# A change to a kernel

A Trainium2 kernel in raw Bass. Each change is traced through the code before it is run; then its result is given, and at the end why.

## The inputs

From the reference program:

~~~python
kernel_name = 'mk_xattn_ffn_d4_seqx_r8_0f51ea'
~~~

The reference program's inputs, by name, type and shape:

~~~text
x: float32 [32, 64, 128]
ctx_1024: float32 [32, 64, 128]
mask_BxS2_bf1: bool [32, 64]
mask_BxSxS2_bk0: bool [32, 64, 64]
L0_xattn_Wq: float32 [128, 128]
L0_xattn_bq: float32 [128]
L0_xattn_Wk: float32 [128, 128]
L0_xattn_bk: float32 [128]
L0_xattn_Wv: float32 [128, 128]
L0_xattn_bv: float32 [128]
L0_xattn_Wo: float32 [128, 128]
L0_xattn_bo: float32 [128]
L0_ffn_w1: float32 [128, 512]
L0_ffn_b1: float32 [512]
L0_ffn_w2: float32 [512, 128]
L0_ffn_b2: float32 [128]
L1_xattn_ln_gamma: float32 [128]
L1_xattn_ln_beta: float32 [128]
L1_xattn_w_q: float32 [128, 1024]
L1_xattn_w_kv: float32 [128, 2048]
L1_xattn_w_out: float32 [1024, 128]
L1_xattn_b_out: float32 [128]
L1_xattn_gate: float32 [1]
L1_ffn_router_w: float32 [128, 14]
L1_ffn_router_b: float32 [14]
L1_ffn_shared_w1: float32 [2, 128, 128]
L1_ffn_shared_b1: float32 [2, 128]
L1_ffn_shared_w2: float32 [2, 128, 128]
L1_ffn_shared_b2: float32 [2, 128]
L1_ffn_routed_w1: float32 [14, 128, 128]
L1_ffn_routed_b1: float32 [14, 128]
L1_ffn_routed_w2: float32 [14, 128, 128]
L1_ffn_routed_b2: float32 [14, 128]
L2_xattn_Wg: float32 [128, 8]
L2_xattn_bg: float32 [8]
L2_xattn_W1: float32 [8, 128, 512]
L2_xattn_b1: float32 [8, 512]
L2_xattn_W2: float32 [8, 512, 128]
L2_xattn_b2: float32 [8, 128]
L2_ffn_w_router: float32 [8, 128]
L2_ffn_w_gate: float32 [8, 352, 128]
L2_ffn_w_up: float32 [8, 352, 128]
L2_ffn_w_down: float32 [8, 128, 352]
L3_xattn_Wq: float32 [128, 128]
L3_xattn_Wk: float32 [128, 128]
L3_xattn_Wv: float32 [128, 128]
L3_xattn_Wo: float32 [128, 128]
L3_ffn_w_gate: float32 [384, 128]
L3_ffn_w_up: float32 [384, 128]
L3_ffn_w_down: float32 [128, 384]
~~~

## The kernel

This version passes the check below. Parts that the changes do not touch are left out, as marked.

~~~python
from contextlib import ExitStack
import concourse.bass as bass
from concourse import mybir
ALU = mybir.AluOpType
ACT = mybir.ActivationFunctionType
F32 = mybir.dt.float32
F32R = mybir.dt.float32r
U8 = mybir.dt.uint8
U32, I32 = mybir.dt.uint32, mybir.dt.int32
AX = mybir.AxisListType.X
P = 128
B, S, D = 32, 64, 128
TOK = B * S
NT = TOK // P
GT = 4
NG = NT // GT
GW = GT * P
H = 16
HP = H // 2
TILE = P
NTILE = 2 * TOK // TILE + 7
NB = NTILE + 1
CH = 8
NCH = 2 * NT // CH
EPS = 1e-5
NEG = -1.0e30
ROUND = 1.5 * 2.0 ** 23
def live(t):
    return not isinstance(t, int) or 0 <= t < NT
def past(t, k):
    return not isinstance(t, int) or t >= k
def before_end(t, k):
    return not isinstance(t, int) or t < NT - k
def pipeline(eng, step, lo, hi, end, first=0):
    for n in range(first, lo):
        step(n, n % 2)
    with eng.Fori(lo, hi - 1, 2) as i:
        step(i, lo % 2)
        step(i + 1, (lo + 1) % 2)
    for n in range(hi, end):
        step(n, n % 2)
class Layer:
    def __init__(self):
        self.tensor = self.vector = self.scalar = self.gpsimd = self.sync = None
        self.done = None
def tile_of(x, t):
    return x[:, bass.ds(t, 1), :].rearrange("p a d -> p (a d)")
def columns(x, t, n):
# ... lines 49 to 54 stand in the diff
    def __call__(self, n):
        return self.sem, self.base + n
CONTINUED = {"routed_hidden_in_psum": "hidden_in_psum", "routed_hidden": "h_ready", "routed_y_in_psum": "y_in_psum",
             "routed_weights_high": "w_high_ready", "routed_weights_split": "w_split", "routed_combined": "combined",
             "routed_rows_turned": "xnT_in_psum", "routed_rows_split": "xnT_ready", "routed_y": "on_ready",
             "x_max": "x1_ready", "rows_max": "mx_ready", "rows_turned": "sm_ready", "one_max": "rc_ready",
             "max_spread": "tmp_ready", "scale_set": "gates_chain", "inv_set": "logits_ready",
             "by_gated_set": "logits_in_psum", "o_inverse": "x_plus_norm", "gate_up_in_psum": "routed_rows_high",
             "gate_up_here": "routed_silu", "gate_up_max": "routed_w_turned"}
class Shared:
    def __init__(self, nc, ctx):
        self.nc, self.ctx, self.counted = nc, ctx, {}
    def sb(self, name, shape, dt=F32):
        return self.ctx.enter_context(self.nc.sbuf_tensor(name, shape, dt))
    def ps(self, name, shape, dt=F32):
        return self.ctx.enter_context(self.nc.psum_tensor(name, shape, dt))
    def sem(self, name):
        return self.ctx.enter_context(self.nc.semaphore(name))
    def counted_semaphore(self, name, total):
        if not total:
            return Signal(None, 0)
        name = CONTINUED.get(name, name)
        sem, base = self.counted.get(name) or (self.sem(name), 0)
        self.counted[name] = (sem, base + total)
        return Signal(sem, base)
class Norm:
    def __init__(self, sh, sb, tag, m, kind="norm"):
        self.st, self.mv = sb(f"{tag}_stats", [P, 2, 6]), sb(f"{tag}_meanvar", [P, 2, 2])
        self.ve, self.rs = sb(f"{tag}_vareps", [P, 2, 1]), sb(f"{tag}_rstd", [P, 2, 1])
        self.stats_chain = sh.counted_semaphore(f"{kind}_stats_chain", 2 * NT)
        self.var_ready = sh.counted_semaphore(f"{kind}_var_ready", NT)
        self.rstd_ready = sh.counted_semaphore(f"{kind}_rstd_ready", NT)
        self.nhalf, self.passed = m.nhalf, m.passed
    def stats(self, dve, x, t, p):
        if past(t, 2):
            dve.wait_ge(*self.rstd_ready(t - 1))
        dve.bn_stats(self.st[:, p, :], x).then_inc(self.stats_chain.sem, 1)
        dve.wait_ge(*self.stats_chain(2 * t + 1))
        apart(dve, self)
        dve.bn_aggr(self.mv[:, p, :], self.st[:, p, :]).then_inc(self.stats_chain.sem, 1)
        dve.wait_ge(*self.stats_chain(2 * t + 2))
        dve.tensor_scalar(self.ve[:, p, :], self.mv[:, p, 1:2], EPS, None, ALU.add).then_inc(self.var_ready.sem, 1)
    def rstd(self, pool, t, p, applied):
        pool.wait_ge(*self.var_ready(t + 1))
        if past(t, 2):
            pool.wait_ge(*applied(t - 1))
        pool.tensor_tensor(self.rs[:, p, :], self.ve[:, p, :], self.nhalf[:, :], ALU.pow).then_inc(self.rstd_ready.sem, 1)
    def apply(self, dve, out, x, t, p):
        dve.wait_ge(*self.rstd_ready(t + 1))
        return dve.tensor_scalar(out, x, self.mv[:, p, 0:1], self.rs[:, p, 0:1], ALU.subtract, ALU.mult)
class NormAll:
    def __init__(self, sh, m, split):
        self.seen = sh.counted_semaphore("all_stats", NT)
        self.aggregated = sh.counted_semaphore("all_aggregated", NT)
        self.var_ready = sh.counted_semaphore("all_var_ready", NG)
        self.rstd_ready = sh.counted_semaphore("all_rstd_ready", NG)
        self.xn_ready = sh.counted_semaphore("all_xn_ready", NG)
        self.xnT_ps = sh.counted_semaphore("all_xnT_in_psum", NG)
        self.xnT_ready = sh.counted_semaphore("all_xnT_ready", NG)
        self.split_ready = sh.counted_semaphore("all_xnT_split", NG if split else 0)
        self.m, self.split = m, split
        self.bank = m.banks[0]
        self.route = None
    def tile_stats(self, dve, t):
        out = self.m.stats[:, bass.ds(t, 1), :].rearrange("p o s -> p (o s)")
        dve.bn_stats(out, tile_of(self.m.X, t)).then_inc(self.seen.sem, 1)
    def stats(self, dve, g, seen=False):
        m = self.m
        ts = slice(g * GT, (g + 1) * GT)
        if not seen:
            for t in range(g * GT, (g + 1) * GT):
                self.tile_stats(dve, t)
        self.aggregate(dve, g)
    def aggregate(self, dve, g):
        m = self.m
        ts = slice(g * GT, (g + 1) * GT)
        dve.wait_ge(*self.seen(g * GT + GT))
        for t in range(g * GT, (g + 1) * GT):
            dve.bn_aggr(m.meanvar[:, t, :], m.stats[:, t, :]).then_inc(self.aggregated.sem, 1)
        dve.wait_ge(*self.aggregated(g * GT + GT))
# ... lines 135 to 149 left out
    def turn(self, pe, g):
# ... lines 151 to 153 left out
        for i in range(GT):
            tr = pe.transpose(self.bank[:, i * P:(i + 1) * P], self.m.xn[:, g * GT + i, :], self.m.ident[:, :])
        tr.then_inc(self.xnT_ps.sem, 1)
    def evacuate(self, act, g):
        act.wait_ge(*self.xnT_ps(g + 1))
        cols = slice(g * GW, (g + 1) * GW)
# ... lines 160 to 162 left out
    def low_part(self, pool, g):
        pool.wait_ge(*self.xnT_ready(g + 1))
        cols = slice(g * GW, (g + 1) * GW)
        hi, lo = self.split
        pool.tensor_tensor(lo[:, cols], self.m.XNT[:, cols], hi[:, cols], ALU.subtract).then_inc(self.split_ready.sem, 1)
def small_head_attention(sh, m, tag, start, w, bias):
# ... lines 169 to 172 left out
    with ExitStack() as scope:
        def sb(name, shape, dt=F32):
            return scope.enter_context(nc.sbuf_tensor(f"{tag}_{name}", shape, dt))
# ... lines 176 to 189 left out
    J0, J1 = m.banks[0], m.banks[1]
# ... lines 191 to 197 left out
    k_ps, k_ready, kexp_ready = signal("k_in_psum", NT), signal("k_ready", NT), signal("kexp_ready", NT)
# ... lines 199 to 207 left out
    def tensor(pe):
        m.begin(pe, start)
        pe.wait_ge(*m.weights0)
        def turn_x(t, p):
# ... lines 212 to 214 left out
            else:
                pe.wait_ge(*k_ready(1))
            pe.transpose(J0[:, 0:P], xn[:, p, :], m.ident[:, :]).then_inc(xnT_ps.sem, 1)
# ... lines 218 to 229 left out
        def keys(t, p):
            if past(t, 1):
                pe.wait_ge(*xnT_ready(t))
            pe.matmul(J0[:, 0:P], w["k"], columns(m.ctxT, t, P), start=True, stop=True).then_inc(k_ps.sem, 1)
        wv = w["v"].rearrange("p (c u d) -> p c u d", u=2, d=dh)
        def values(t, p):
# ... lines 236 to 238 left out
            for b in range(2):
                for u in range(2):
                    mm = pe.matmul(J1[u * S:(u + 1) * S, b * S:(b + 1) * S], ctx1[:, p, b * S:(b + 1) * S],
                                   wv[:, :, u, :], start=True, stop=True)
            mm.then_inc(v_ps.sem, 1)
        def turn_probs(t, p):
# ... lines 245 to 247 left out
            for c in range(HP):
                tr = pe.transpose(pP[:, c // 4, c % 4 * P:c % 4 * P + P],
                                  prob[:, p, 2 * c:2 * c + 2, :].rearrange("p h k -> p (h k)"), m.ident[:, :])
                if c % 4 == 3:
                    tr.then_inc(probT_ps.sem, 1)
        def turn_out(t, p):
# ... lines 254 to 256 left out
            pe.transpose(J2[:, 0:P], on[:, p, :], m.ident[:, :]).then_inc(oT_ps.sem, 1)
        def queries(t, p, last=False):
            pe.wait_ge(*xnT_ready(t + 1))
            if not last:
                pe.wait_ge(*k_ready(t + 2))
# ... lines 262 to 297 left out
    def scalar(act):
# ... lines 299 to 305 left out
        def values(t, p):
# ... lines 307 to 311 left out
            for u in range(2):
                rows = slice(u * S, (u + 1) * S)
                act.activation(vbd[rows, p, :, u::2, 0:dh], J1[rows, 0:P].rearrange("p (b c d) -> p b c d", b=2, d=dh),
                               ACT.Copy).then_inc(v_ready.sem, 1)
        def step(n, p):
# ... lines 317 to 322 left out
            if live(n):
# ... lines 324 to 326 left out
                evac(kT[:, p, :], J0[:, 0:P], k_ps, t + 1, k_ready, bias["k"])
# ... lines 328 to 351 left out
    def gpsimd(pool):
# ... lines 353 to 359 left out
        def step(n, p):
            if live(n + 1):
                norm.rstd(pool, n + 1, 1 - p, xn_ready)
            if live(n):
                t = n
                pool.wait_ge(*k_ready(t + 1))
# ... lines 366 to 375 left out
                pool.tensor_copy(ctx1[:, p, :], columns(m.ctxT, t, P)).then_inc(ctx1_ready.sem, 1)
# ... lines 377 to 430 left out
class AheadOfAttention:
    def __init__(self, sh, m, w, store):
# ... lines 433 to 435 left out
        self.k_ps, self.k_ready = sh.counted_semaphore("k_in_psum", NG), sh.counted_semaphore("k_ready", NG)
        self.v_ps, self.v_ready = sh.counted_semaphore("v_in_psum", NG), sh.counted_semaphore("v_ready", NG)
    def keys(self, pe):
        m = self.m
        pe.wait_ge(*m.turns.ready(3 * m.turns.E))
        for g in range(NG):
            pe.matmul(m.banks[2 + g], self.w["k"], m.ctxT[:, g * GW:(g + 1) * GW], start=True, stop=True
                      ).then_inc(self.k_ps.sem, 1)
    def keep_keys(self, act):
        for g in range(NG):
            act.wait_ge(*self.k_ps(g + 1))
            act.activation(self.kT[:, g * GW:(g + 1) * GW], self.m.banks[2 + g], ACT.Copy).then_inc(self.k_ready.sem, 1)
    def values(self, pe):
        m = self.m
        wv = self.w["v"].rearrange("p (c u d) -> p c u d", u=2, d=D // H)
        for g in range(NG):
# ... lines 452 to 455 left out
            for i in range(GT):
                for b in range(2):
                    at = (g * GT + i) * P + b * S
                    for u in range(2):
                        mm = pe.matmul(m.banks[6 + g % 2][u * S:(u + 1) * S, i * P + b * S:i * P + (b + 1) * S],
                                       m.ctxT[:, at:at + S], wv[:, :, u, :], start=True, stop=True)
# ... lines 462 to 467 left out
def prepared_attention(sh, m, tag, masks, w, ahead):
# ... lines 469 to 472 left out
    with ExitStack() as scope:
        def sb(name, shape, dt=F32):
            return scope.enter_context(nc.sbuf_tensor(f"{tag}_{name}", shape, dt))
# ... lines 476 to 486 left out
    L.norm = norm
    pS, pP, pO, J2 = (m.pair0, m.wide[0]), m.wide[1], m.banks[6], m.banks[7]
    free = m.all_written["E3"]
    signal = sh.counted_semaphore
    vones = signal("vones_set", 5)
    q_ps, q_all = signal("q_in_psum", NG), signal("q_ready", NG)
    qT_ready, kexp_ready, vbd_ready = signal("ctx1_ready", NT), signal("kexp_ready", NT), signal("vbd_filled", 2 * NT)
    scores_ready, mx_ready, sub_ready = signal("scores_ready", NT), signal("max_chain", NT), signal("sub_ready", NT)
    prob_ready, probT_ps, probT_ready = signal("prob_ready", NT), signal("probT_in_psum", 2 * NT), signal("probT_ready", 2 * NT)
    o_ps, rc_chain, on_ready = signal("o_in_psum", NT), signal("rc_chain", 2 * NT), signal("on_ready", NT)
    oT_ps, oT_ready, out_ps = signal("oT_in_psum", NT), signal("oT_ready", NT), signal("out_in_psum", NT)
    x_done = signal("x_done", NT)
    L.done = x_done(NT)
    LO, HI, END = 7, NT - 1, NT + 5
    def tensor(pe):
        pe.wait_ge(*free)
        pe.wait_ge(*masks)
        def queries(g):
            norm.turn(pe, g)
            pe.wait_ge(*norm.xnT_ready(g + 1))
            if g >= 2:
                pe.wait_ge(*q_all(g - 1))
            pe.matmul(m.banks[6 + g % 2], w["q"], m.XNT[:, g * GW:(g + 1) * GW], start=True, stop=True
                      ).then_inc(q_ps.sem, 1)
        def scores(t, p):
            pe.wait_ge(*qT_ready(t + 1))
            pe.wait_ge(*kexp_ready(t + 1))
            if past(t, 2):
                pe.wait_ge(*sub_ready(t - 1))
            apart(pe, m)
            for u in range(2):
                pe.matmul(pS[p][:, u, :].rearrange("p (h k) -> p h k", k=S), m.hidden_square[:, :],
                          m.hidden_keys[:, bass.ds(t, 1), :].broadcast_to([P, HP, S]), start=True, stop=False,
                          skip_group_check=True)
            for b in range(2):
                for u in range(2):
                    rows = slice(u * S, (u + 1) * S)
                    mm = pe.matmul(pS[p][b * S:(b + 1) * S, u, :], qT[rows, p, b * S:(b + 1) * S],
                                   kexp[rows, p, b].rearrange("p h k -> p (h k)"), start=False, stop=True,
                                   skip_group_check=True)
            mm.then_inc(scores_ready.sem, 1)
        def turn_out(t, p):
            pe.wait_ge(*on_ready(t + 1))
            if past(t, 1):
                pe.wait_ge(*oT_ready(t))
            pe.transpose(J2[:, 0:P], on[:, p, :], m.ident[:, :]).then_inc(oT_ps.sem, 1)
        def weigh_values(t, p):
            pe.wait_ge(*probT_ready(2 * t + 2))
            pe.wait_ge(*vbd_ready(2 * t + 2))
            if past(t, 1):
                pe.wait_ge(*on_ready(t))
            for c in range(HP):
                for b in range(2):
                    mm = pe.matmul(pO[b * S:(b + 1) * S, c * 18:c * 18 + 18], probT[:, p, c, b * S:(b + 1) * S],
                                   vbd[:, p, b, 2 * c:2 * c + 2, :].rearrange("p h d -> p (h d)"),
                                   start=True, stop=True)
            mm.then_inc(o_ps.sem, 1)
        def project(t, p):
            pe.wait_ge(*oT_ready(t + 1))
            if past(t, 1):
                pe.wait_ge(*x_done(t))
            pe.matmul(J2[:, P:2 * P], oT[:, p, :], w["o"], start=True, stop=True).then_inc(out_ps.sem, 1)
        def turn_probs(t, p):
            pe.wait_ge(*prob_ready(t + 1))
            if past(t, 1):
                pe.wait_ge(*probT_ready(2 * t))
            for c in range(HP):
                tr = pe.transpose(pP[:, c // 4, c % 4 * P:c % 4 * P + P],
                                  prob[:, p, 2 * c:2 * c + 2, :].rearrange("p h k -> p (h k)"), m.ident[:, :])
                if c % 4 == 3:
                    tr.then_inc(probT_ps.sem, 1)
        def step(n, p):
            q = 1 - p
            if live(n):
                scores(n, p)
            if live(n - 3):
                turn_out(n - 3, q)
            if live(n - 2):
                weigh_values(n - 2, p)
            if live(n - 3):
# ... lines 567 to 573 stand in the diff
        scores(1, 1)
        queries(3)
        pe.wait_ge(*q_all(NG))
        turn_probs(0, 0)
        pipeline(pe, step, LO, HI, END, 2)
    def scalar(act):
        def queries(g):
            norm.evacuate(act, g)
            act.wait_ge(*q_ps(g + 1))
            act.activation(m.XNT[:, g * GW:(g + 1) * GW], m.banks[6 + g % 2], ACT.Copy).then_inc(q_all.sem, 1)
        def values(t, p):
            if past(t, 2):
                act.wait_ge(*o_ps(t - 1))
            for u in range(2):
                rows = slice(u * S, (u + 1) * S)
                act.activation(vbd[rows, p, :, u::2, 0:dh],
                               ahead.v[rows, bass.ds(t, 1), :, :].rearrange("p o b (c d) -> p (o b) c d", d=dh),
                               ACT.Copy).then_inc(vbd_ready.sem, 1)
        def exps(t, p):
            act.wait_ge(*sub_ready(t + 1))
            pr = prob[:, p].rearrange("p h k -> p (h k)")
            act.activation(pr, pr, ACT.Exp, scale=scale).then_inc(prob_ready.sem, 1)
        def step(n, p):
            q = 1 - p
            if live(n - 3):
                t = n - 3
                act.wait_ge(*oT_ps(t + 1))
                if past(t, 2):
                    act.wait_ge(*out_ps(t - 1))
                act.activation(oT[:, q, :], J2[:, 0:P], ACT.Copy).then_inc(oT_ready.sem, 1)
            if live(n - 1):
                values(n - 1, q)
            if live(n - 1):
                t = n - 1
                if past(t, 2):
                    act.wait_ge(*o_ps(t - 1))
                for half in range(2):
                    act.wait_ge(*probT_ps(2 * t + half + 1))
                    act.activation(probT[:, q, 4 * half:4 * half + 4, :].rearrange("p c q -> p (c q)"), pP[:, half, :],
                                   ACT.Copy).then_inc(probT_ready.sem, 1)
            if live(n):
                exps(n, p)
        for g in range(3):
            queries(g)
        act.wait_ge(*vones(5))
        exps(0, 0)
        queries(3)
        pipeline(act, step, LO, HI, END, 1)
    def gpsimd(pool):
        pool.wait_ge(*free)
        pool.memset(vbd[:, :, :, :, :].rearrange("p a b h d -> p (a b h d)"), 0.0).then_inc(vones.sem, 1)
        for u in range(2):
            for a in range(2):
                pool.wait_ge(*vones(1 + 2 * u + a))
                pool.memset(vbd[u * S:(u + 1) * S, a, :, u::2, dh:dh + 1], 1.0).then_inc(vones.sem, 1)
        pool.wait_ge(*vones(5))
        pool.wait_ge(*ahead.k_ready(NG))
        def spread_keys(t, p):
            if past(t, 2):
                pool.wait_ge(*scores_ready(t - 1))
            for b in range(2):
                kk = ahead.kT[:, bass.ds(t * P + b * S, S)].rearrange("p (o k) -> p o k", o=1)
                ke = pool.tensor_tensor(kexp[:, p, b], kk.broadcast_to([P, HP, S]),
                                        m.hmask[:, :].rearrange("p (h o) -> p h o", o=1).broadcast_to([P, HP, S]),
                                        ALU.mult)
            ke.then_inc(kexp_ready.sem, 1)
        def queries(t, p):
            pool.wait_ge(*q_all(t // GT + 1 if isinstance(t, int) and t < LO else NG))
            pool.tensor_copy(qT[:, p, :], columns(m.XNT, t, P)).then_inc(qT_ready.sem, 1)
        def step(n, p):
            if live(n):
                spread_keys(n, p)
                queries(n, p)
        for t in range(2):
            spread_keys(t, t)
        for g in range(3):
            norm.rstd(pool, g)
        for t in range(2):
            queries(t, t)
        norm.rstd(pool, 3)
# ... lines 654 to 660 left out
        after = m.norm_after[tag]
# ... lines 662 to 701 left out
def wide_head_attention(sh, m, tag, start, w):
# ... lines 703 to 706 left out
    with ExitStack() as scope:
        def sb(name, shape, dt=F32):
            return scope.enter_context(nc.sbuf_tensor(f"{tag}_{name}", shape, dt))
# ... lines 710 to 726 left out
    J0, J1 = m.banks[0], m.banks[1]
# ... lines 728 to 737 left out
    k_ps, k_ready = signal("k_in_psum", 2 * NT), signal("k_ready", 2 * NT)
# ... lines 739 to 750 left out
    def tensor(pe):
        m.begin(pe, start)
        pe.wait_ge(*m.dispatch.owner_ready(1))
        def keys(t, p):
            for j in range(2):
                if past(t, 1):
                    pe.wait_ge(*q_ready(2 * t - 1 + j))
                for c in range(4):
                    cc = 4 * j + c
                    mm = pe.matmul((J1, J0)[j][:, c * P:(c + 1) * P], w["k"][:, cc * P:(cc + 1) * P],
                                   columns(m.ctxT, t, P), start=True, stop=True)
                mm.then_inc(k_ps.sem, 1)
        def values(t, p):
            pe.wait_ge(*ctx1_ready(t + 1))
            wv = w["v"].rearrange("p (c u d) -> p c u d", u=2, d=dh)
            for b in range(2):
                if before_end(t, 2):
                    pe.wait_ge(*k_ready(2 * t + b + 5))
# ... lines 769 to 772 left out
                for u in range(2):
                    mm = pe.matmul((J1, J0)[b][u * S:(u + 1) * S, :], ctx1[:, p, b * S:(b + 1) * S], wv[:, :, u, :],
                                   start=True, stop=True)
                mm.then_inc(v_ps.sem, 1)
        def turn_x(t, p):
# ... lines 778 to 780 left out
            else:
                pe.wait_ge(*k_ready(2 * t + 2))
            pe.transpose(J0[:, 0:P], xn[:, p, :], m.ident[:, :]).then_inc(xnT_ps.sem, 1)
        def queries(t, p):
            pe.wait_ge(*xnT_ready(t + 1))
            for j in range(2):
                if j == 0:
                    if past(t, 2):
                        pe.wait_ge(*v_ready(2 * t - 3))
                    else:
                        pe.wait_ge(*k_ready(2 * t + 1))
                for c in range(4):
                    cc = 4 * j + c
                    mm = pe.matmul((J1, J0)[j][:, c * P:(c + 1) * P], w["q"][:, cc * P:(cc + 1) * P], xnT[:, p, :],
                                   start=True, stop=True)
                mm.then_inc(q_ps.sem, 1)
        def scores(t, p):
            pe.wait_ge(*q_ready(2 * t + 2))
            pe.wait_ge(*k_ready(2 * t + 2))
# ... lines 800 to 809 left out
        def turn_probs(t, p):
# ... lines 811 to 815 left out
            for c in range(HP):
                tr = pe.transpose(pP[:, c // 4, c % 4 * P:c % 4 * P + P],
                                  prob[:, p, 2 * c:2 * c + 2, :].rearrange("p h k -> p (h k)"), m.ident[:, :])
# ... lines 819 to 833 left out
        def turn_out(t, p):
# ... lines 835 to 839 left out
            for c in range(HP):
                tr = pe.transpose(pP[:, c // 4, c % 4 * P:c % 4 * P + P], on[:, p, c * P:(c + 1) * P], m.ident[:, :])
# ... lines 842 to 874 left out
    def scalar(act):
        m.begin(act, start)
        def step(n, p):
# ... lines 878 to 893 left out
            if live(n - 1):
# ... lines 895 to 897 left out
                for j in range(2):
                    act.wait_ge(*q_ps(2 * t + j + 1))
                    act.activation(qT[:, q, 4 * j:4 * j + 4, :].rearrange("p c q -> p (c q)"), (J1, J0)[j],
# ... lines 901 to 909 left out
            if live(n):
# ... lines 911 to 913 left out
                for j in range(2):
                    act.wait_ge(*k_ps(2 * t + j + 1))
                    act.activation(kT[:, p, 4 * j:4 * j + 4].rearrange("p c b k -> p (c b k)"), (J1, J0)[j],
                                   ACT.Copy).then_inc(k_ready.sem, 1)
# ... lines 918 to 924 left out
    def gpsimd(pool):
        m.begin(pool, start)
        def context(t, p):
            if past(t, 2):
                pool.wait_ge(*v_ps(2 * t - 2))
            pool.tensor_copy(ctx1[:, p, :], columns(m.ctxT, t, P)).then_inc(ctx1_ready.sem, 1)
# ... lines 931 to 945 left out
    def vector(dve):
        m.begin(dve, start)
        def step(n, p):
# ... lines 949 to 992 left out
            if live(n - 2):
# ... lines 994 to 996 left out
                for b in range(2):
                    dve.wait_ge(*v_ps(2 * t + b + 1))
                    dve.tensor_copy(v[:, p, b].rearrange("p c d -> p (c d)"), (J1, J0)[b]).then_inc(v_ready.sem, 1)
# ... lines 1000 to 1011 left out
def experts(sh, m, tag, start, spec):
    nc = sh.nc
    E, C, gated, router, ER = spec["E"], spec["C"], spec.get("gated"), spec.get("router"), spec.get("ER", 0)
# ... lines 1015 to 1019 left out
    with ExitStack() as scope:
        def sb(name, shape, dt=F32):
            return scope.enter_context(nc.sbuf_tensor(f"{tag}_{name}", shape, dt))
# ... lines 1023 to 1026 left out
        h = sb("h", [P, 2, C, GW])
        if gated:
            sg = sb("sg", [P, 2, GW])
# ... lines 1030 to 1038 left out
    J0, J1 = m.banks[0], m.banks[1]
    norm = NormAll(sh, m, (XH, XL))
    xn, XNT, xn_ready, xnT_ready = m.xn, m.XNT, norm.xn_ready, norm.xnT_ready
    begun, after, beside = spec.get("begun", 0), spec.get("then_norm"), spec.get("beside")
    ring = m.banks[2:6]
    pair = [m.banks[2:4], m.banks[4:6], [J0, J1]]
    Y = [m.banks[6], m.banks[7]]
# ... lines 1046 to 1091 left out
    def y_bank(e, g):
        return (Y + [J0, J1])[g] if four and not has(e, 1) else Y[g % 2]
# ... lines 1094 to 1136 left out
    def route(pe, g):
        of = m.ctxT if router == "ctx" else XNT
        if router == "x":
            pe.wait_ge(*xnT_ready(g + 1))
        for t in range(g * GT, (g + 1) * GT):
            mm = pe.matmul(J1[:, t * ER:(t + 1) * ER], of[:, t * P:(t + 1) * P], spec["wr"], start=True, stop=True)
# ... lines 1143 to 1145 left out
    def tensor(pe):
# ... lines 1147 to 1151 left out
        if beside:
            for g in range(NG):
                beside.logit_products(pe, J1, m.ctxT, spec["beside_wr"], g)
# ... lines 1155 to 1163 left out
        def turn_weights(e, p):
            pe.wait_ge(*w_loaded[p](loads(e, p)))
            for k in range(3):
# ... lines 1167 to 1172 left out
                for c in range(C):
                    tr = pe.transpose((J0, J1, J0)[k][:, c * P:(c + 1) * P], raw[:, p, k, c * P:(c + 1) * P],
                                      m.ident[:, :])
# ... lines 1176 to 1178 left out
        def one(e, p):
# ... lines 1180 to 1189 left out
            def first(g):
                cols = slice(g * GW, (g + 1) * GW)
# ... lines 1192 to 1206 left out
            def second(e, p, g):
                u = NG * e + g
                if beside and g == 0:
                    beside.rank_products(pe, J1)
# ... lines 1211 to 1221 left out
            def between(g):
                if beside and g in (1, 2):
                    for j in range(2 * g - 2, 2 * g):
                        beside.table_products(pe, J1, j)
# ... lines 1226 to 1238 left out
        def middle():
# ... lines 1240 to 1244 left out
            for j in range(E * NT // P):
                tr = pe.transpose(J0[:, j * P:(j + 1) * P], gv[:, j * P:(j + 1) * P], m.ident[:, :])
            tr.then_inc(gT_ps.sem, 1)
            pe.wait_ge(*gT_ready(1))
            for g in range(NG):
# ... lines 1250 to 1252 left out
                pe.matmul(J1[:, :], gT[:, g * GT // R, :], b2sel[:, lo:lo + GT, :].rearrange("p t d -> p (t d)"),
                          start=True, stop=True).then_inc(b2_ps.sem, 1)
        over_experts(pe, one, middle)
    def scalar(act):
# ... lines 1257 to 1265 left out
        def turned(e, p):
            for k in range(3):
# ... lines 1268 to 1271 left out
                act.activation(dst, (J0, J1, J0)[k][:, 0:C * P], ACT.Copy).then_inc(w_turned.sem, 1)
# ... lines 1273 to 1304 left out
        if beside:
            beside.table(act, J1)
# ... lines 1307 to 1320 left out
    def gpsimd(pool):
# ... lines 1322 to 1348 left out
        if beside:
            for j in range(NCH):
                beside.owners(pool, j)
    def vector(dve):
# ... lines 1353 to 1373 left out
        if router:
            dve.wait_ge(*lg_ps(NG))
            lg = J1[:, 0:NT * ER].rearrange("p (t e) -> p t e", e=ER)
# ... lines 1377 to 1409 left out
        if beside:
            beside.choose(dve, J1, spec["beside_br"])
# ... lines 1412 to 1420 left out
        def one(e, p):
# ... lines 1422 to 1433 left out
            def second(e, p, g):
                u = NG * e + g
                if beside and g == 0:
                    beside.slots(dve, J1)
# ... lines 1438 to 1464 left out
        def middle():
            if router and spec.get("b2"):
                dve.wait_ge(*combined(NG * (E - 2) - 1))
                for g in range(NG):
                    dve.wait_ge(*b2_ps(g + 1))
                    xg = m.X[:, g * GT:(g + 1) * GT, :].rearrange("p t d -> p (t d)")
                    dve.tensor_tensor(xg, xg, J1[:, :], ALU.add).then_inc(b2_added.sem, 1)
# ... lines 1472 to 1475 left out
class Dispatch:
    def __init__(self, sh, m, tag, E, like=None):
        self.m, self.E = m, E
        signal = sh.counted_semaphore
        if like is None:
# ... lines 1481 to 1483 left out
            self.both, self.upto, self.ahead = (sb(f"route_{k}", [P, E, NT]) for k in ("both", "upto", "ahead"))
# ... lines 1485 to 1494 left out
        else:
            self.logits, self.first, self.second, self.work, self.at = (
                like.logits, like.first, like.second, like.work, like.at)
            self.both, self.upto, self.ahead = like.both, like.upto, like.ahead
# ... lines 1499 to 1506 left out
        self.blk_ready = signal("route_is_block_ready", NCH)
        self.ab_ready, self.ab_used = signal("route_ab_ready", NCH), signal("route_ab_used", NCH)
# ... lines 1509 to 1529 left out
    def choose(self, dve, bank, br):
# ... lines 1531 to 1547 left out
        dve.tensor_tensor(self.ahead[:, :, :], self.upto[:, :, :], self.both[:, :, :], ALU.subtract
# ... lines 1549 to 1560 left out
    def rank_products(self, pe, bank):
# ... lines 1562 to 1565 left out
        pe.matmul(bank[:, 0:NT * E], self.m.ones[:, :], one(self.ahead), start=False, stop=True, skip_group_check=True)
# ... lines 1567 to 1616 left out
    def table_products(self, pe, bank, j):
        p = j % 2
        pe.wait_ge(*self.ab_ready(j + 1))
        for k in range(CH):
            mm = pe.matmul(bank[:, 0:NB], self.Bm[:, p, k, :], self.A[:, p, k, :], start=j == 0 and k == 0,
                           stop=j == NCH - 1 and k == CH - 1, skip_group_check=True)
        mm.then_inc(self.ab_used.sem, 1)
    def table(self, act, bank):
        act.wait_ge(*self.ab_used(NCH))
# ... lines 1626 to 1647 left out
class TurnedWeights:
# ... lines 1649 to 1654 left out
    def begin(self, raw, src, bank, ident):
        self.raw, self.src, self.bank, self.ident = raw, src, bank, ident
# ... lines 1657 to 1659 left out
        p, raw = e % 2, self.raw
        if e == 0:
            sp.wait_ge(*self.zeroed(1))
        if e >= 2:
            sp.wait_ge(*self.in_psum(3 * e - 3))
        for k in range(2):
            src = self.src[k][e]
            sp.dma_start(raw[:, p, k, 0:2 * P].rearrange("p (c h) -> p c h", h=P),
                         src[0:2 * P, :].rearrange("(c p) h -> p c h", p=P)).then_inc(self.raw_here[p].sem, 16)
            sp.dma_start(raw[0:96, p, k, 2 * P:3 * P], src[2 * P:352, :]).then_inc(self.raw_here[p].sem, 16)
        sp.dma_start(raw[:, p, 2, 0:352], self.src[2][e]).then_inc(self.raw_here[p].sem, 16)
    def turn(self, pe, q):
        e, k = q // 3, q % 3
        pe.wait_ge(*self.raw_here[e % 2](80 * (e // 2 + 1)))
        if q >= 1:
            pe.wait_ge(*self.ready(q))
        for c in range(self.C):
            tr = pe.transpose(self.bank[:, c * P:(c + 1) * P], self.raw[:, e % 2, k, c * P:(c + 1) * P], self.ident)
        tr.then_inc(self.in_psum.sem, 1)
    def keep(self, act, q):
        e, k = q // 3, q % 3
        n = self.C * P
        dst = self.last[:, e, :, :].rearrange("p c d -> p (c d)") if k == 2 else self.first[:, e, k * n:(k + 1) * n]
        act.wait_ge(*self.in_psum(q + 1))
        act.activation(dst, self.bank[:, 0:n], ACT.Copy).then_inc(self.ready.sem, 1)
def dispatched_experts(sh, m, tag, start, spec):
    nc = sh.nc
    E, C, gated, disp = spec["E"], spec["C"], spec.get("gated"), spec["dispatch"]
    W1, W2, back, turns = spec["w1"], spec["w2"], spec["back"], spec.get("turns")
    L = Layer()
    with ExitStack() as scope:
        def sb(name, shape, dt=F32):
            return scope.enter_context(nc.sbuf_tensor(f"{tag}_{name}", shape, dt))
        xg, XT = sb("rows", [P, 4, D]), sb("XT", [P, 2, TILE])
        h, y = sb("h", [P, 2, C, TILE]), sb("y", [P, 3, D])
        WE = sb("weights", [P, 2, W1.shape[2]])
        if gated:
            sg = sb("sg", [P, 2, C, TILE])
        if turns:
            turns.begin(sb("raw", [P, 2, 3, 3 * P]), spec["turn_from"], m.banks[5], m.ident[:, :])
    norm = NormAll(sh, m, None) if gated else NormRows(sh, m)
    xn_ready = norm.xn_ready
    T, Y, J1 = m.banks[0:2], m.banks[6:8], m.banks[1]
    rows, yrows = m.rows_dram, m.y_dram
    signal = sh.counted_semaphore
    def uses(n, k):
        return (NTILE + n - 1 - k) // n
    rows_stored = signal("routed_rows_stored", 16 * NG)
    x_here = [signal(f"routed_rows_here{k}", 16 * uses(4, k)) for k in range(4)]
    xT_ps, xT_ready = signal("routed_rows_turned", NTILE), signal("routed_rows_split", NTILE)
    a_ps, h_ready, s_ready = signal("routed_hidden_in_psum", (2 if gated else 1) * NTILE), signal("routed_hidden", NTILE), signal("routed_silu", NTILE if gated else 0)
    w_ready = signal("routed_weights_ready", NTILE)
    y_ps, y_out = signal("routed_y_in_psum", NTILE), signal("routed_y", NTILE)
    y_sent = [signal(f"routed_y_sent{k}", 16 * uses(3, k)) for k in range(3)]
    y_here = [signal(f"routed_y_here{g}", 32) for g in range(NG)]
    taken, combined = signal("routed_first_taken", NT), signal("routed_combined", NG)
    L.done = combined(NG)
    m.all_written[tag] = y_out(NTILE)
    L.norm = norm
    m.split_free, m.weights_here = [], []
    def turned_at(n):
        return n - 2 if turns and 0 <= n - 2 < 3 * turns.E else None
    def sync(sp):
        for g in range(NG):
            sp.wait_ge(*xn_ready(g + 1))
            sp.dma_start(rows[g * GW:(g + 1) * GW, :].rearrange("(t p) d -> p t d", p=P),
                         m.xn[:, g * GT:(g + 1) * GT, :]).then_inc(rows_stored.sem, 16)
        m.begin(sp, start)
        if turns:
            for e in range(turns.E):
                turns.load(sp, e)
        for k in range(3):
            sp.wait_ge(*y_sent[k](16 * uses(3, k)))
        for g in range(NG):
            for k in range(2):
                at = k * TOK + g * GW
                sp.dma_start(back[:, k, g * GT:(g + 1) * GT, :],
                             yrows[at:at + GW, :].rearrange("(t p) d -> p t d", p=P)).then_inc(y_here[g].sem, 16)
    def tensor(pe):
        if spec.get("late"):
# ... lines 1740 to 1753 stand in the diff
        pe.wait_ge(*spec["weights_here"])
        def turn(i):
            pe.wait_ge(*x_here[i % 4](16 * (i // 4 + 1)))
            if i >= 2:
                pe.wait_ge(*xT_ready(i - 1))
            pe.transpose(T[i % 2][:, 0:P], xg[:, i % 4, :], m.ident[:, :]).then_inc(xT_ps.sem, 1)
        def products(out, p, k0):
            for c in range(C):
                mm = pe.matmul(out[:, c * P:(c + 1) * P], WE[:, p, (k0 + c) * P:(k0 + c + 1) * P], XT[:, p, :],
                               start=True, stop=True)
            mm.then_inc(a_ps.sem, 1)
        def first(i):
            p = i % 2
            pe.wait_ge(*xT_ready(i + 1))
            pe.wait_ge(*w_ready(i + 1))
            if gated:
                if i >= 2:
                    pe.wait_ge(*h_ready(i - 1))
                products(m.banks[2 + p], p, 0)
                products(m.banks[4 + p], p, C)
            else:
                if i >= 3:
                    pe.wait_ge(*h_ready(i - 2))
                products(m.banks[2 + i % 3], p, 0)
        def second(i):
            p = i % 2
            e = pe.value_load(disp.expert[0:1, i:i + 1], min_val=0, max_val=E - 1)
            pe.wait_ge(*h_ready(i + 1))
            if i >= 2:
                pe.wait_ge(*y_out(i - 1))
            for c in range(C):
                mm = pe.matmul(Y[p][:, 0:P], h[:, p, c, :],
# ... lines 1786 to 1791 stand in the diff
            if i + 1 < NTILE:
                turn(i + 1)
            if i >= 1:
                second(i - 1)
            if turned_at(i) is not None:
                turns.turn(pe, turned_at(i))
        second(NTILE - 1)
    def scalar(act):
        if spec.get("late"):
            spec["late"].scalar(act)
        if gated:
            m.ahead.keep_keys(act)
            for g in range(NG):
                norm.evacuate(act, g)
            m.ahead.keep_values(act)
            disp.table(act, J1)
        m.begin(act, start)
        act.wait_ge(*disp.expert_ready(1))
        def rows_turned(i):
            act.wait_ge(*xT_ps(i + 1))
            if i >= 2:
                act.wait_ge(*a_ps(2 * i - 2))
            act.activation(XT[:, i % 2, :], T[i % 2][:, 0:P], ACT.Copy).then_inc(xT_ready.sem, 1)
        def weights(i):
            e = act.value_load(disp.expert[0:1, i:i + 1], min_val=0, max_val=E - 1)
            if i >= 2:
                act.wait_ge(*a_ps(2 * i - 2))
            act.activation(WE[:, i % 2, :], W1[:, bass.ds(e, 1), :].rearrange("p o f -> p (o f)"), ACT.Copy).then_inc(w_ready.sem, 1)
        def silu(i):
            p = i % 2
            act.wait_ge(*a_ps(2 * i + 1))
            if i >= 2:
                act.wait_ge(*h_ready(i - 1))
            act.activation(sg[:, p, :, :].rearrange("p c s -> p (c s)"), m.banks[2 + p][:, 0:C * P], ACT.Silu
                           ).then_inc(s_ready.sem, 1)
        def hidden(i):
            p = i % 2
            e = act.value_load(disp.expert[0:1, i:i + 1], min_val=0, max_val=E - 1)
            act.wait_ge(*a_ps(i + 1))
            if i >= 2:
                act.wait_ge(*y_ps(i - 1))
            for c in range(C):
                ac = act.activation(h[:, p, c, :], m.banks[2 + i % 3][:, c * P:(c + 1) * P], spec["func"],
                                    bias=spec["b1"][:, bass.ds(e * C + c, 1)])
            ac.then_inc(h_ready.sem, 1)
        if gated:
            act.wait_ge(*spec["weights_here"])
            weights(0)
            rows_turned(0)
            for i in range(NTILE):
                if i + 1 < NTILE:
                    weights(i + 1)
                silu(i)
                if i + 1 < NTILE:
                    rows_turned(i + 1)
            disp.gate_exps(act)
        else:
            for i in range(NTILE):
                hidden(i)
                if turned_at(i) is not None:
                    turns.keep(act, turned_at(i))
    def gpsimd(pool):
        for g in range(NG):
            norm.rstd(pool, g)
        if gated:
            for j in range(NCH):
                disp.owners(pool, j)
        m.begin(pool, start)
        if turns:
            turns.zero(pool)
        pool.wait_ge(*disp.token_ready(1))
        pool.wait_ge(*rows_stored(16 * NG))
        def fetch(i):
            if i >= 4:
                pool.wait_ge(*xT_ps(i - 3))
            pool.indirect_dma_start(out=xg[:, i % 4, :], out_offset=None, in_=rows[:, :],
                                    in_offset=bass.IndirectOffsetOnAxis(ap=disp.token_of[:, i:i + 1], axis=0)
                                    ).then_inc(x_here[i % 4].sem, 16)
        def send(i):
            pool.wait_ge(*y_out(i + 1))
            if i == 0:
                pool.wait_ge(*disp.place_ready(1))
            pool.indirect_dma_start(out=yrows[:, :], in_=y[:, i % 3, :], in_offset=None,
                                    out_offset=bass.IndirectOffsetOnAxis(ap=disp.place_of[:, i:i + 1], axis=0)
# ... lines 1876 to 1883 left out
    def vector(dve):
        norm.apply(dve, NG - 1)
        if gated:
            disp.choose(dve, J1, None)
            disp.slots(dve, J1)
            for j in range(NCH):
                disp.places(dve, j)
            disp.experts_of_tiles(dve)
            disp.indices(dve)
        m.begin(dve, start)
        dve.wait_ge(*disp.expert_ready(1))
# ... lines 1895 to 1899 left out
        def weights(i):
            e = dve.value_load(disp.expert[0:1, i:i + 1], min_val=0, max_val=E - 1)
# ... lines 1902 to 1913 left out
        def output(i):
            if not gated:
                e = dve.value_load(disp.expert[0:1, i:i + 1], min_val=0, max_val=E - 1)
# ... lines 1917 to 1940 left out
        disp.gates(dve)
        dve.wait_ge(*disp.gate_ready(1))
        after = m.norm_after[tag]
        for g in range(NG):
            dve.wait_ge(*y_here[g](32))
            for k in range(2):
                if k:
                    dve.wait_ge(*taken(g * GT + GT))
                for t in range(g * GT, (g + 1) * GT):
                    st = dve.scalar_tensor_tensor(out=m.X[:, t, :], in0=back[:, k, t, :], scalar=disp.gate[:, k, t:t + 1],
# ... lines 1951 to 1960 left out
def quantised_ffn(sh, m, tag, start, w):
# ... lines 1962 to 1966 left out
    with ExitStack() as scope:
        def sb(name, shape, dt=F32):
            return scope.enter_context(nc.sbuf_tensor(f"{tag}_{name}", shape, dt))
        G, U, SG = (sb(name, [P, K, GW]) for name in ("gate", "up", "sig"))
# ... lines 1971 to 1974 left out
    J0, J1 = m.banks[0], m.banks[1]
# ... lines 1976 to 2005 left out
    def tensor(pe):
# ... lines 2007 to 2010 left out
        def spread_max(r):
            pe.wait_ge(*rows_max(r + 1))
            pe.transpose(J0[0:1, 0:P], a1[:, r:r + 1], m.ident[:, :]).then_inc(turned.sem, 1)
            pe.wait_ge(*one_max(r + 1))
            pe.matmul(J1[:, 0:1], m.ones[0:1, :], b1[0:1, r:r + 1], start=True, stop=True).then_inc(spread_ps.sem, 1)
        spread_max(X_)
        def gate_up(g):
            pe.wait_ge(*x_q(g + 1))
            for j in range(2 * C):
                if not isinstance(g, int) or g >= 1:
                    pe.wait_ge(*gu_here(2 * C * g - 2 * C + j + 1))
                pe.matmul(m.banks[2 + j], w["gu"][:, j * P:(j + 1) * P], columns(XNT, g, GW), start=True,
# ... lines 2023 to 2086 left out
    def vector(dve):
# ... lines 2088 to 2097 left out
        def find_scale(r, src, seen, count, by=1.0 / QMAX):
# ... lines 2099 to 2103 left out
            dve.tensor_scalar(scale[:, r:r + 1], J1[:, 0:1], by, 1e-12, ALU.mult, ALU.max).then_inc(scale_set.sem, 1)
# ... lines 2105 to 2109 left out
        def quantise_x(n):
            if isinstance(n, int) and n >= NG:
                pass
            else:
                dve.tensor_scalar(columns(XNT, n, GW), columns(XNT, n, GW), inv[:, X_:X_ + 1], ROUND, ALU.mult,
                                  ALU.add).then_inc(x_a.sem, 1)
            if not isinstance(n, int) or n >= 1:
                dve.wait_ge(*x_a(n))
                quantise(dve, columns(XNT, n - 1, GW), X_).then_inc(x_q.sem, 1)
# ... lines 2119 to 2175 left out
def late_preparation(sh, m, ins, load):
# ... lines 2177 to 2192 left out
    def vector(dve, n):
# ... lines 2194 to 2200 left out
        if n == 2:
            dve.tensor_scalar(m.hidden_keys[:, :, :], m.valid[:, :, :], -1.0, 1.0, ALU.mult, ALU.add).then_inc(mask_set, 1)
            dve.tensor_scalar(m.hidden_square[:, :], m.ident[:, :], NEG, None, ALU.mult).then_inc(mask_set, 1)
# ... lines 2204 to 2222 left out
    def tensor(pe):
        for k in range(4):
            tr = pe.transpose(m.banks[0][:, k * P:(k + 1) * P], w3_raw[:, k, :], m.ident[:, :])
        tr.then_inc(turned_ps, 1)
        pe.wait_ge(chain, 7)
        for k in range(3):
            if k >= 1:
                pe.wait_ge(turned, k)
            for c in range(C):
                tr = pe.transpose(m.banks[1 - k % 2][:, c * P:(c + 1) * P], q[:, k, c * P:(c + 1) * P], m.ident[:, :])
# ... lines 2233 to 2244 left out
def build(nc, ins, out, which=tuple(range(8))):
    ctx = ExitStack()
    with ctx:
# ... lines 2248 to 2253 left out
        m.ctxT = sb("ctxT", [P, TOK])
# ... lines 2255 to 2258 left out
        m.ident = sb("ident", [P, P])
# ... lines 2260 to 2266 left out
        m.banks = [psum[:, i, :] for i in range(8)]
# ... lines 2268 to 2405 left out
        makers[6] = lambda st: prepared_attention(sh, m, "A3", masks_set, w3, m.ahead)
# ... lines 2407 to 2415 left out
        for k in which:
            if k == 5:
                m.ahead = AheadOfAttention(sh, m, w3, e2_first)
# ... lines 2419 to 2439 left out
        def _(sp):
# ... lines 2441 to 2460 left out
        def _(pool):
            pool.memset(m.ident[:, :], 0.0).then_inc(consts, 1)
# ... lines 2463 to 2465 left out
            pool.affine_select(out=m.ident[:, :], in_=m.ident[:, :], compare_op=ALU.not_equal, fill=1.0,
# ... lines 2467 to 2503 left out
        def _(pe):
            pe.wait_ge(consts, 4)
            for g in range(NG):
# ... lines 2507 to 2509 left out
                for i in range(4):
                    tr = pe.transpose(m.banks[g % 2][:, i * P:(i + 1) * P], ctx_raw[:, 4 * g + i, :], m.ident[:, :])
                tr.then_inc(turned_ps, 1)
            pe.wait_ge(bias_loaded, 48)
            pe.transpose(m.banks[2][:, 0:3], rows0[:, :], m.ident[0:3, 0:3]).then_inc(turned_ps, 1)
# ... lines 2515 to 2518 left out
            pe.transpose(m.banks[2][:, 0:nrow], rows[0:nrow, :], m.ident[0:nrow, 0:nrow]).then_inc(turned_ps, 1)
            pe.wait_ge(rows_set, 1)
            pe.transpose(m.banks[3][:, 0:NT], rows_f[:, :], m.ident[0:NT, 0:NT]).then_inc(rows_ps, 1)
# ... lines 2522 to 2524 left out
        def _(act):
# ... lines 2526 to 2529 left out
            for g in range(NG):
                act.wait_ge(turned_ps, g + 1)
                act.activation(m.ctxT[:, g * GW:(g + 1) * GW], m.banks[g % 2], ACT.Copy).then_inc(turned, 1)
# ... lines 2533 to 2542 left out
        def _(dve):
# ... lines 2544 to 2575 left out
~~~

## The check

Each version is built for the chip and then run in the instruction-level simulator with its race detector on. The run must end, and the outputs must be finite and agree with the reference within bounds. A version can fail by a data race, a semaphore race, a deadlock, NaN or inf, wrong values, a read of memory that it has not written, or a refusal by the build. The simulator fills memory that was never written with NaN and refuses most reads of bytes that still belong to an earlier tile.

## Change 1, to the kernel above

~~~diff
--- before.py
+++ after.py
@@ -49,6 +49,9 @@
     return x[:, bass.ds(t * n, n)]
 def apart(eng, m):
     eng.sem_inc(m.passed, 1)
+def idle_products(pe, m, n):
+    for _ in range(n):
+        pe.matmul(m.banks[4], m.ident[:, :], m.ctxT[:, 0:GW], start=True, stop=True)
 class Signal:
     def __init__(self, sem, base):
         self.sem, self.base = sem, base
@@ -567,7 +570,9 @@
                 project(n - 3, q)
             if live(n - 1):
                 turn_probs(n - 1, q)
+        idle_products(pe, m, 12)
         queries(0)
+        idle_products(pe, m, 2)
         queries(1)
         scores(0, 0)
         queries(2)
@@ -1740,14 +1745,19 @@
             spec["late"].tensor(pe)
         if gated:
             m.ahead.keys(pe)
+            pe.wait_ge(*m.ahead.k_ready(NG))
+            idle_products(pe, m, 8)
             for g in range(NG):
+                idle_products(pe, m, (0, 2, 2, 0)[g])
                 norm.turn(pe, g)
                 pe.wait_ge(*norm.xnT_ready(g + 1))
                 disp.logit_products(pe, J1, m.XNT, spec["wr"], g)
+            idle_products(pe, m, 5)
             disp.rank_products(pe, J1)
             m.ahead.values(pe)
-            for j in range(NCH):
-                disp.table_products(pe, J1, j)
+            disp.table_products(pe, J1, 0)
+            idle_products(pe, m, 4)
+            disp.table_products(pe, J1, 1)
             pe.wait_ge(*disp.owner_ready(1))
         m.begin(pe, start)
         pe.wait_ge(*disp.expert_ready(1))
@@ -1786,6 +1796,7 @@
                                W2[:, bass.ds(e, 1), c, :].rearrange("p o d -> p (o d)"),
                                start=c == 0, stop=c == C - 1)
             mm.then_inc(y_ps.sem, 1)
+        idle_products(pe, m, 6 if gated else 12)
         turn(0)
         for i in range(NTILE):
             first(i)
~~~

### Trace

1. The diff, hunk by hunk.
 - Hunk 1 adds `idle_products(pe, m, n)`: n matmuls into `m.banks[4]`, stationary `m.ident`, moving `m.ctxT[:, 0:GW]`, with `start=True, stop=True` and no semaphore.
 - Hunk 2 (`prepared_attention`, PE) adds 12 such products before `queries(0)` and 2 before `queries(1)`.
 - Hunk 3 (`dispatched_experts`, PE, gated) adds a wait on `m.ahead.k_ready(NG)`, then 8 products, then 0/2/2/0 per group, then 5 before `rank_products`. It also replaces the `for j in range(NCH)` loop of `table_products` by calls with j = 0 and j = 1, with 4 products between them.
 - Hunk 4 adds 6 (gated) or 12 products before `turn(0)`.

2. Operands of the new matmul. GT = 4, so GW = 4 * 128 = 512, and the output is 128 x 512 fp32 = 2048 bytes per partition, exactly one bank. The Trainium skill's PSUM page allows one matmul up to one bank. `ident` is [128, 128] and `ctxT` is [128, 2048], both F32 by the default of `sb`. TensorE reads SBUF and writes PSUM, so the form is legal. `ident` is written by GpSimd during setup and `ctxT` by `act.activation(m.ctxT[:, g * GW:(g + 1) * GW], ...)`. Both have printed PE readers, `turn` and `keys` among them, ahead of the gated insertion.

3. Hunk 2, bank 4. Can an E3 read of bank 4 still be open? The PE first passes `pe.wait_ge(*free)`, with `free = m.all_written["E3"]`, set as `y_out(NTILE)`. The last `second` waits for `h_ready(NTILE)` before its products, so the last hidden values had left banks 2 to 5 before that y could exist. What `m.wide[1]` maps to is not printed, but if it covers bank 4 its first writer, `turn_probs(0, 0)`, comes later on the same PE queue, with its own wait on `prob_ready(1)`. No conflict is seen here.

4. Hunk 3, the new wait. `keys` writes `m.banks[2 + g]` for g = 0..3, so g = 2 lands in bank 4. `keep_keys` waits `k_ps(g + 1)`, copies bank 2 + g out and increments `k_ready.sem`. Four increments reach base + 4 = `k_ready(NG)`. Does ACT need anything from the PE beyond `keys` to get there? In `scalar`, `m.ahead.keep_keys(act)` is the first gated call, after only the `late` part, whose PE half also precedes `keys`. The wait is satisfiable, and it puts the copy of bank 4 before the first idle product.

5. Hunk 3, bank 4 during the preface. `norm.turn` writes `self.bank`, which is `m.banks[0]`. The routing products go to J1, bank 1. `values` goes to `m.banks[6 + g % 2]`. None is bank 4, and the keys copies are complete by step 4. The idle products between accumulations in J1 use another bank, so their `start=True` clears the written-bits of bank 4 alone; the Trainium skill's PSUM page limits that clearing to the one 2 KiB bank.

6. Hunk 3, the unrolled loop. Are two calls the whole of `range(NCH)`? TOK = 32 * 64 = 2048 and NT = 2048 // 128 = 16. NCH = 2 * NT // CH = 32 // 8 = 4. The old loop ran j = 0, 1, 2, 3; the new text runs j = 0 and j = 1 only. The other user agrees with four: in `experts`, `between(g)` for g in (1, 2) runs `range(2 * g - 2, 2 * g)`, which is 0, 1 and then 2, 3.

7. The counts that follow from it. Each `table_products` call ends in `mm.then_inc(self.ab_used.sem, 1)`. Let the base of this dispatch's `ab_used` be b.
 - j = 0: `start=True` at k = 0; the semaphore reaches b + 1.
 - j = 1: all eight matmuls have `start=False`; `stop` needs j == NCH - 1 = 3, so it is false; the semaphore reaches b + 2.
 - j = 2 and j = 3 are never issued, so nothing from this function raises it to b + 3 or b + 4.

 The consumer is `table(act, bank)`, whose first line is `act.wait_ge(*self.ab_used(NCH))`, hence b + 4. The signal was declared with `signal("route_ab_used", NCH)`, four increments per dispatch.

8. Could some other increment fill the gap? The name `route_ab_used` is not a key of CONTINUED and no printed entry maps to it. A dispatch that shares the semaphore has its own range: an earlier one ends at b, and a later one would start only at b + 4. `owners` (Pool) and `places` (DVE) still run four times, but `ab_used` reports that the PE has consumed a chunk, and the printed producer is `table_products`. Their bodies are left out. If the double buffer p = j % 2 makes chunk j wait for `ab_used(j - 1)`, then chunk 3 needs b + 2, which is reached. The producers can finish, then, and the extra chunks stay unread.

9. Who is held. ACT in gated `scalar` runs `keep_keys`, four `evacuate`, `keep_values`, then `disp.table(act, J1)` and stays at b + 4 with b + 2 present. Everything after it on ACT, `rows_turned` and `weights` included, is never issued. The PE goes on to `pe.wait_ge(*disp.owner_ready(1))`; the line that sets it is left out, but the table built on ACT is its natural source. Were that wait to pass, `first(0)` would still wait for `xT_ready(1)`, which ACT's `rows_turned(0)` gives. So no schedule lets the PE get through the layer, and the ACT wait does not depend on timing.

10. Hunk 4. In the gated case bank 4 holds only idle results, and `products(m.banks[4 + p], ...)` follows in PE order. In the ungated case the 12 products come after `m.begin(pe, start)` and before `turn(0)`, while the first real use of bank 4 was `first(2)`. The guard moves from the row chain to `begin`, whose body is left out. `start` reads as the completion of the previous layer, and no printed line shows a reader of bank 4 still open there. This stays a minor open point.

11. Weighing. The bank 4 accesses of hunks 2 and 3 close on `y_out(NTILE)`, `h_ready` and `k_ready(NG)`; hunk 4 rests partly on an unseen helper. The certain fault is the lost half of the table loop: two increments where `ab_used(NCH)` demands four. The forecast is that the gated dispatched layer hangs, with ACT waiting in `table` for ever.

Verdict before the run: it deadlocks (chance of passing: 3 in 100).

### Result

The version deadlocked.

~~~text
DeadlockException: Deadlock detected!
simulate(): machine quiescent with 12 timeline(s) still parked — deadlock:
  The program has branches, so an instruction said to be still to come may never run.
  Core 0: ACT is stuck at I-11308 (Activation, kernel.py:1631): route_ab_used (Sem129) is 6 and must be >= 8. Everything found on this core that adds to it has run; PE I-6338 (Matmult, kernel.py:1626) is the last in program order.
  Core 0: SP is stuck at I-231 (EventSemaphore, just before kernel.py:1741): routed_y_sent0 (Sem215) is 208 and must be >= 416. PL I-1028 (DMACopy, kernel.py:1885) would add 16, but comes 15 instructions after I-1003, where PL is stuck; 12 more instructions would add to it.
  Core 0: DVE is stuck at I-15849 (TensorScalarPtr, kernel.py:1636): route_owner_ready (Sem130) is 1 and must be >= 2. ACT I-11308 (Activati
~~~

## Trying a fix

Steps 6, 7 and 9 found it: ACT holds `route_ab_used` at 6 and needs 8, base 4 plus two of four increments. DVE and SP follow from it; the message is cut at DVE. `disp.table_products(pe, J1, 1)` must become calls for chunks 1 to 3.

~~~diff
--- before.py
+++ after.py
@@ -1758,5 +1758,6 @@
             disp.table_products(pe, J1, 0)
             idle_products(pe, m, 4)
-            disp.table_products(pe, J1, 1)
+            for j in range(1, NCH):
+                disp.table_products(pe, J1, j)
             pe.wait_ge(*disp.owner_ready(1))
         m.begin(pe, start)
~~~

Chunks 0 to 3 are now issued once each, in order, so `route_ab_used` reaches 8 and chunk 3 carries the closing `stop`. The four idle products stay between chunks 0 and 1 and write only bank 4, which leaves the sum in `J1` alone. The remaining risk is a second fault hidden by the deadlock. No printed line shows one, so a pass is likely. Chance of passing: 91 in 100.

The patched version passed the check.

The run confirms that with all four chunks issued the program ends and its results agree in the simulator; the patched version was not run on a chip. The patch cures the fault. It gives up nothing of the change: the four idle products stay between chunks 0 and 1, while chunks 1 to 3 follow each other as in the kernel before the change. That SP follows from the same fault was inferred, since the printed message does not show what holds Pool, on which SP waits; the pass bears it out. No hunk was tested alone, so none is proven by itself.

## Why change 1 failed

The rule that decides the case is that a wait whose increments are never issued cannot end. It comes from the code and the message. Before the change, the bound `NCH` in the loop header tied the number of calls to the count that `table` waits for. A chip would hang as well, since the missing increments are missing from the program; not run there.

The trace in hindsight. The forecast before the first run was right, and steps 6 and 7 decided it. Step 8's double-buffer account and step 9's link from the table to `owner_ready` rested on left-out lines. The message supports the latter, since it ties the wait for `route_owner_ready` to the stuck ACT instruction. Step 10's doubt about bank 4 after `m.begin` concerns lines that the repair leaves alone. The patched version passed with them, which settles it for the simulator only.

To carry over. When a loop is unrolled to put work between its trips, evaluate its bound and compare the increments still issued with the count that the consumer waits for.
